# Causal linear attention followed by a routed mixture-of-experts layer

A Trainium2 kernel in raw Bass, and a series of changes to it. Each change is traced through the code, then its result is given.

The kernel normalises tokens, runs causal linear attention over 16 quads of four token tiles (`NQ` = 16, `HALF` = 4, `NCH` = 8), and routes each token to one of `E` = 8 experts. PE projects, transposes and multiplies into PSUM banks, ACT and DVE empty them, Pool masks scores and scatters routed rows to `slots_d`, and SP loads tokens and weights and stores attention results. Finished chunks of `tokens` and the tiles of `xT` are reused for biases and expert weights. A second phase loads 71 slots through 16 buffers, runs each through its expert, and Pool adds the results to the output by indirect DMA. Named semaphores, raised by the producing instruction and awaited by count, order all engines and DMAs.

## The inputs

The reference program's inputs, by name, type and shape:

~~~text
L0_attn_x: float32 [8, 1024, 128]
L0_attn_W_qkv: float32 [128, 384]
L0_attn_W_o: float32 [128, 128]
L0_ffn_centroids: float32 [8, 128]
L0_ffn_ln_g: float32 [8, 128]
L0_ffn_ln_b: float32 [8, 128]
L0_ffn_w1: float32 [8, 512, 128]
L0_ffn_b1: float32 [8, 512]
L0_ffn_w2: float32 [8, 128, 512]
L0_ffn_b2: float32 [8, 128]
~~~

## The kernel

This version passes the check below. Parts that the changes do not touch are left out, as marked.

~~~python
import concourse.bass as bass
from concourse import mybir
from contextlib import ExitStack
F32, BF16 = mybir.dt.float32, mybir.dt.bfloat16
I32, U32 = mybir.dt.int32, mybir.dt.uint32
ALU = mybir.AluOpType
ACT = mybir.ActivationFunctionType
AX = mybir.AxisListType.X
def reach(eng, sem, value):
    if value > 0:
        eng.wait_ge(sem, value)
def moe_attention_kernel(nc, x, w_qkv, w_o, centroids, ln_g, ln_b, w1, b1, w2, b2, out):
    B, L, D = x.shape
    E, F, _ = w1.shape
    P = 128
    H = 16
    DK = D // H
    NCH = L // P
    NT = B * NCH
    NTOK = B * L
    HALF = B // 2
    NQ = NT // HALF
    G = 4
    J = H // G
    FC = F // P
    NS = NT + E - 1
    ROW = D + 4
    RING = 8
    ROUNDS = (NS + RING - 1) // RING
    DEEP = 16
    EPS = 1e-5
    BATCH = G * HALF
    NB = NT // BATCH
    CH = 64
    NC = P // CH
    PAIRS = J // 2
    LATE = 9
    RT = 72
    assert RT >= NTOK // P + 1
    PAIR = 2
    NH = NT // PAIR
    ROUTED = LATE * HALF // PAIR
    STEPS = [(0, 0, B // 2), (0, B // 2, B)] + [(c, 0, B) for c in range(1, NCH)]
    RAW = 3
    x_v = x.rearrange("b (c p) d -> p c b d", p=P)
    slots_d = nc.dram_tensor("slots_d", ((E * RT + 1) * P, ROW), F32, kind="Internal").ap()
# ... lines 47 to 50 left out
    with ctx:
        def sb(name, shape, dt=F32):
            return ctx.enter_context(nc.sbuf_tensor(name, shape, dt))
        def sem(name):
            return ctx.enter_context(nc.semaphore(name))
        S = {}
        def s(name):
            if name not in S:
                S[name] = sem(name)
            return S[name]
        def bcast(v, axis, n):
            shape = list(v.shape)
            return v.unsqueeze(axis).to_broadcast(shape[:axis] + [n] + shape[axis:])
        WE = F + FC * D
        CW = B * D
        tokens = sb("tokens", [P, NCH * CW])
        xin = tokens[:, :].rearrange("p (c b d) -> p c b d", c=NCH, b=B)
        b2b = tokens[:, 0:E * D].rearrange("p (e d) -> p e d", d=D)
        lbb = tokens[:, CW:CW + E * D].rearrange("p (e d) -> p e d", d=D)
        ws = tokens[:, 2 * CW:2 * CW + 3 * WE].rearrange("p (a w) -> p a w", a=3)
        WSC = 2 + (3 * WE + CW - 1) // CW
        assert E * D <= CW and WSC <= NCH - 1
        rows = sb("rows", [P, NT, ROW])
        xT = sb("xT", [P, NT, P])
        wts = xT[:, :, :].rearrange("p t k -> p (t k)")
# ... lines 76 to 84 left out
        NSM = E * FC + 3 * E
# ... lines 86 to 104 left out
        TW = NC * PAIRS * CH
        pr = sb("pr", [P, 2, G, PAIR * TW])
        y = sb("y", [P, 2, HALF * P])
        SW = J * DK
        GW = 64
# ... lines 110 to 140 left out
        tmp_nt2 = sb("tmp_nt2", [P, NT])
        top = sb("top", [P, NT])
        pos_i = sb("pos_i", [P, NT], I32)
        eid_i = sb("eid_i", [P, NS + RING], I32)
        place = sb("place", [P, NS + 1])
        place_i = sb("place_i", [P, NS + 1], I32)
        xs = rows[:, 0:DEEP, :]
        empty = sb("empty", [P, ROW])
        xss = wide[:, 0:2 * D].rearrange("p (a d) -> p a d", a=2)
        xsT = wide[:, 2 * D:4 * D].rearrange("p (a d) -> p a d", a=2)
        assert NS * E >= 4 * D
        room = qx[:, :, :, :, :].rearrange("p a i j t -> p (a i j t)")
        ht = room[:, 0:2 * F].rearrange("p (a f) -> p a f", a=2)
        ye = room[:, 2 * F:2 * F + DEEP * D].rearrange("p (k d) -> p k d", d=D)
        yb = room[:, 2 * F + DEEP * D:2 * F + DEEP * D + 2 * D].rearrange("p (a d) -> p a d", a=2)
        BANK = 512
        sc = ctx.enter_context(nc.psum_tensor("sc", [P, G * BANK], F32))
        SC = [sc[:, g * BANK:(g + 1) * BANK] for g in range(G)]
        banks = [ctx.enter_context(nc.psum_tensor(f"bank{i}", [P, BANK], F32)) for i in range(4)]
        FA, FB, Y = banks[0], banks[1], banks[2:4]
        RANK = HALF * GW
        def own_columns(up, par, c):
            v = vz[CH * up:CH * (up + 1), par, c, 0, 0, 0, 2 * DK * up:2 * DK * up + DK]
            return bass.AP(tensor=vz, offset=v.offset,
                           ap=[[2 * NC * HALF * G * PAIRS * SW, CH], [PAIRS * SW, HALF * G], [SW + DK, PAIRS], [1, DK]])
        def values_of(up, c):
            return vp[CH * c:CH * (c + 1), :].rearrange("p (q j d) -> p q j d", j=J, d=DK)[:, :, 2 * up:2 * up + 2, :]
        def by_act(h):
            return 1 if h < ROUTED else 0
        def inner(k):
            return SC[2 + k % 2] if k else FA
        def out_early(n):
            return n % 2 == 1 and n < 9
        block = ctx.enter_context(nc.Block())
        def expert_registers(eng):
            return [eng.alloc_register(f"expert{j}") for j in range(RING + 4)]
        def load_experts(eng, regs, i):
            eng.load(regs, eid_i[0:1, RING * i:RING * i + RING + 4])
            return [eng.snap(r, min_val=0, max_val=E - 1) for r in regs]
        @block.sync
        def _(sp):
            def load_tokens(c):
                sp.dma_start(xin[:, c, :, :], x_v[:, c, :, :]).then_inc(s(f"x_in{c + 1}"), 16)
            def load_w1(e):
                reach(sp, s("w1_ps"), e - RAW + 1)
                reach(sp, s("b1_fold"), e - RAW + 1)
                sp.dma_start(w1raw[:, e % RAW, :, :], w1.rearrange("e (c p) d -> p e c d", p=P)[:, e, :, :])\
                  .then_inc(s(f"w_in{e % RAW}"), 16)
            def load_w2(e):
                reach(sp, s("w2_ps"), e - RAW + 1)
                sp.dma_start(w2raw[:, e % RAW, :], w2.rearrange("e d f -> d e f")[:, e, :])\
                  .then_inc(s(f"w_in{e % RAW}"), 16)
            def fill_tails():
                sp.wait_ge(s("zero_ready"), 2)
                sp.dma_start(slots_d[E * RT * P:(E * RT + 1) * P, :], empty[:, :]).then_inc(s("tails"), 16)
                sp.wait_ge(s("tail_ready"), 1)
                regs = [sp.alloc_register(f"tail{e}") for e in range(E)]
                sp.load(regs, tail_i[0:1, 0:E])
                for e in range(E):
                    row = sp.snap(regs[e], min_val=0, max_val=((E - 1) * RT + RT - 1) * P)
                    sp.dma_start(slots_d[bass.ds(row, P), :], empty[:, :]).then_inc(s("tails"), 16)
            for st, (c, lo, hi) in enumerate(STEPS[:2]):
                sp.dma_start(xin[:, c, lo:hi, :], x_v[:, c, lo:hi, :]).then_inc(s(f"x_in{st}"), 16)
# ... lines 204 to 212 left out
            def store_quad(n):
                c, half = n // 2, n % 2
                sp.wait_ge(s("res_ready"), n + 1)
                sp.dma_start(out_v[:, c, half * HALF:(half + 1) * HALF, :], xin[:, c, half * HALF:(half + 1) * HALF, :])\
                  .then_inc(s(f"attn_out{half}"), 16)
            def stored(quads):
                for half in range(2):
                    sp.wait_ge(s(f"attn_out{half}"), 16 * ((quads + 1 - half) // 2))
            for n in range(NQ - 1):
                e = n - 5 if 5 <= n < 5 + RAW else n - 9 + RAW if n >= 9 and n - 9 + RAW < E else None
                sp.wait_ge(s("kT_ps"), n + 2)
                if n + 4 < NCH:
                    load_tokens(n + 4)
                if n == 6:
                    stored(n - 1)
                    sp.dma_start(lbb, ln_b.partition_broadcast(P)).then_inc(s("lb_in"), 16)
                if n == 8:
                    stored(n - 1)
                    sp.dma_start(b2b, b2.partition_broadcast(P)).then_inc(s("b2_in"), 16)
                if e is not None:
                    load_w1(e)
# ... lines 234 to 243 left out
            def load_slots(i):
                last = min(RING, NS - RING * i)
                sp.load(tiles[0:last], place_i[0:1, RING * i:RING * i + last])
                for j in range(last):
                    k = RING * i + j
                    a = k % DEEP
                    tile = sp.snap(tiles[j], min_val=0, max_val=E * RT)
                    reach(sp, s(f"out_done{a}"), 16 * (k // DEEP))
                    sp.dma_start(xs[:, a, :], slots_v[:, bass.ds(tile, 1), :]).then_inc(s(f"se_in{a}"), 16)
            sp.wait_ge(s("eid_ready"), 1)
            sp.wait_ge(s("tails"), 16 * (E + 1))
            for a in range(2):
                sp.wait_ge(s(f"scattered{a}"), 16 * NT // 2)
            load_slots(0)
            store_quad(NQ - 2)
# ... lines 259 to 261 left out
            for a in range(DEEP):
                sp.wait_ge(s(f"out_done{a}"), 16 * ((NS - a + DEEP - 1) // DEEP))
        @block.gpsimd
        def _(pool):
            pool.memset(ident[:, :], 0.0).then_inc(s("pool_c"), 1)
            pool.memset(causal[:, :], 1.0).then_inc(s("pool_c"), 1)
            pool.memset(headmask[:, :], 1.0).then_inc(s("pool_c"), 1)
            pool.memset(ones_v[:, :], 1.0).then_inc(s("pool_c"), 1)
            pool.memset(empty[:, :], 0.0).then_inc(s("zero_ready"), 1)
            pool.wait_ge(s("pool_c"), 4)
            pool.affine_select(out=ident[:, :], in_=ident[:, :], compare_op=ALU.not_equal, fill=1.0, base=0,
# ... lines 273 to 285 left out
            pool.iota(iot_i[:, :], [[1, NS]], base=0, channel_multiplier=0).then_inc(s("pool_m"), 1)
            pool.iota(id_i[:, :].rearrange("p (c b) -> p c b", b=B), [[P, NCH], [L, B]], base=0,
                      channel_multiplier=1).then_inc(s("pool_m"), 1)
            pool.iota(tail0_i[:, :], [[RT * P, E]], base=0, channel_multiplier=0).then_inc(s("pool_m"), 1)
            pool.wait_ge(s("zero_ready"), 1)
            pool.memset(empty[:, D + 2:D + 3].bitcast(I32), NTOK).then_inc(s("zero_ready"), 1)
            pool.wait_ge(s("pool_m"), 8)
            pool.wait_ge(s("lnx_dve"), 2)
            for c in range(NC):
                pool.memset(vz[:, 1, c, :, :, :, :], 0.0).then_inc(s("vz_zero1"), 1)
            pool.wait_ge(s("vz_zero1"), NC)
            sent = [0]
            def ln_norm(st, tiles):
# ... lines 299 to 305 left out
            def values_own(n):
                pool.wait_ge(s("v_sb"), n + 1)
                reach(pool, s("av_ps"), 2 * (n - 1))
                if n == 0:
                    pool.wait_ge(s("vz_zero0"), NC)
                reach(pool, s("pr_even"), min(2 * n, ROUTED))
                for a in range(2):
                    reach(pool, s(f"scattered{a}"), 16 * ((sent[0] + 1 - a) // 2))
                pool.tensor_copy(own_columns(0, n % 2, 0), values_of(0, 0))
                pool.tensor_copy(own_columns(1, n % 2, 1), values_of(1, 1)).then_inc(s("vz_own"), 1)
                pool.wait_ge(s("vz_own"), n + 1)
            def mask_scores(h):
                pool.wait_ge(s("se_sb"), h + 1)
                pv = pr[:, h % 2, 0, :].rearrange("p (j t) -> p j t", t=CH)
                pool.tensor_tensor(pv, pv, bcast(causal[:, :], 1, PAIR * TW // CH), ALU.mult).then_inc(s("pr_even"), 1)
            def send_rows(count):
                for t in range(sent[0], min(NT, sent[0] + count)):
                    if t % BATCH == 0:
                        pool.wait_ge(s("route_done"), t // BATCH + 1)
                        pool.wait_ge(s("rows_done"), t // BATCH + 1)
                    pool.indirect_dma_start(slots_d, bass.IndirectOffsetOnAxis(ap=pos_i[:, t:t + 1], axis=0),
                                            rows[:, t, :], None)\
                        .then_inc(s(f"scattered{t % 2}"), 16)
                    sent[0] = t + 1
            def state_middle(n):
# ... lines 331 to 335 left out
                else:
                    pool.tensor_tensor(smid[:, :, :], state[:, half * HALF:(half + 1) * HALF, :], dstate[:, 0, :, :],
                                       ALU.add).then_inc(s("smid_ready"), 1)
            def state_end(n):
                half = n % 2
# ... lines 341 to 343 left out
                pool.tensor_tensor(state[:, half * HALF:(half + 1) * HALF, :], smid[:, :, :], dstate[:, 1, :, :],
                                   ALU.add).then_inc(s("state_ready"), 1)
            values_own(0)
            for h in range(ROUTED):
                n = h // 2
                mask_scores(h)
                if h % 2 == 0:
# ... lines 351 to 357 left out
                    else:
                        pool.wait_ge(s("q_ps"), n + 2)
                        send_rows(1)
                else:
                    if n + 1 >= NCH:
                        send_rows(1)
                    if n + 1 < LATE:
                        values_own(n + 1)
                    if n >= 3:
                        send_rows(2)
            for h in range(ROUTED, NH):
                n = h // 2
                pool.wait_ge(s("sc_ps"), h + 1)
                send_rows(1)
                if h % 2 == 0:
                    pool.wait_ge(s("av_ps"), h)
                    send_rows(1)
                    if n + 1 < NQ:
                        pool.wait_ge(s("q_ps"), n + 2)
                        send_rows(1)
                elif n + 1 < NQ:
                    pool.wait_ge(s("v_ps"), n + 2)
                    send_rows(1)
                    pool.wait_ge(s("out_ps"), n)
                    send_rows(1)
                    pool.wait_ge(s("w2_ps"), n - 6)
                    send_rows(1)
            assert sent[0] == NT
            for half in range(2):
                pool.wait_ge(s(f"attn_out{half}"), 16 * NCH)
            def scatter_out(k):
                a = k % DEEP
                pool.wait_ge(s("ye_ready"), k + 1)
                pool.indirect_dma_start(out_rows,
                                        bass.IndirectOffsetOnAxis(ap=xs[:, a, D + 2:D + 3].bitcast(U32), axis=0),
                                        ye[:, a, :], None, bounds_check=NTOK - 1, oob_is_err=False,
                                        compute_op=ALU.add).then_inc(s(f"out_done{a}"), 16)
            for k in range(NS):
                scatter_out(k)
        @block.scalar
        def _(act):
            def ln_root(st):
                c, lo, hi = STEPS[st]
                act.wait_ge(s("mv_ready"), st + 1)
                if c >= 2:
                    act.wait_ge(s("rstd_ready"), c)
                nc.scalar.activation(std[:, c % 2, lo:hi], mv[:, c * B + lo:c * B + hi, 1], ACT.Sqrt, bias=eps[:, 0:1])\
                    .then_inc(s("std_ready"), 1)
# ... lines 406 to 413 left out
            def xT_copy(u, bank):
                act.wait_ge(s("xT_ps"), u + 1)
                nc.scalar.activation(xT[:, HALF * u:HALF * (u + 1), :],
                                     bank[:, :].rearrange("p (i t) -> p i t", t=P), ACT.Copy).then_inc(s("xT_sb"), 1)
            def affT_copy(b):
                act.wait_ge(s("affT_ps"), b + 1)
                reach(act, s("aff_ps"), b)
                nc.scalar.activation(affT[:, :], Y[0][:, :], ACT.Copy).then_inc(s("affT_sb"), 1)
            def q_expand(n, j):
                if j == 0:
                    act.wait_ge(s("q_ps"), n + 1)
                    reach(act, s("sc_ps"), 2 * (n - 1))
                ins = nc.scalar.activation(qx[:, n % 2, :, j, :], FA[:, :].rearrange("p (i t) -> p i t", t=P), ACT.Copy,
# ... lines 427 to 429 left out
            def q_copy(n):
                reach(act, s("inter_ps"), n - 1)
                nc.scalar.activation(qT[:, n % 2, :], FA[:, :], ACT.Copy).then_inc(s("qT_sb"), 1)
            def k_square(n):
                act.wait_ge(s("kn_sb"), n + 1)
                reach(act, s("kvar_ready"), n)
                nc.scalar.activation(sq[:, :], kn[:, n % 2, :], ACT.Square).then_inc(s("sq_ready"), 1)
            def k_root(n):
                act.wait_ge(s("kvar_ready"), n + 1)
                reach(act, s("krs_ready"), n)
                nc.scalar.activation(kstd[:, :], kvar[:, :], ACT.Sqrt, scale=1.0 / DK, bias=eps[:, 0:1])\
                    .then_inc(s("kstd_ready"), 1)
            def second_root(b):
                act.wait_ge(s("var2_ready"), b + 1)
                tiles = slice(b * BATCH, (b + 1) * BATCH)
                nc.scalar.activation(tmp_nt2[:, tiles], tmp_nt[:, tiles], ACT.Sqrt, bias=eps[:, 0:1])\
                    .then_inc(s("std2_ready"), 1)
            def score_copy(h):
                act.wait_ge(s("sc_ps"), h + 1)
                reach(act, s("av_ps"), h - 1)
                nc.scalar.activation(pr[:, h % 2, 0, :], SC[0], ACT.Copy).then_inc(s("se_sb"), 1)
            def values_own(n):
                act.wait_ge(s("v_sb"), n + 1)
                reach(act, s("av_ps"), 2 * (n - 1))
                nc.scalar.activation(own_columns(0, n % 2, 0), values_of(0, 0), ACT.Copy)
                nc.scalar.activation(own_columns(1, n % 2, 1), values_of(1, 1), ACT.Copy).then_inc(s("vz_own"), 1)
            def values_across(n):
                act.wait_ge(s("v_sb"), n + 1)
                if n < 2:
                    act.wait_ge(s(f"vz_zero{n}"), NC)
                reach(act, s("av_ps"), 2 * (n - 1))
                nc.scalar.activation(own_columns(0, n % 2, 1), values_of(0, 1), ACT.Copy)
                nc.scalar.activation(own_columns(1, n % 2, 0), values_of(1, 0), ACT.Copy).then_inc(s("vz_across"), 1)
            def small_copy():
                act.wait_ge(s("small_ps"), 1)
                nc.scalar.activation(smallT[:, 0:NSM], Y[1][:, 0:NSM], ACT.Copy).then_inc(s("small_sb"), 1)
            def kT_copy(n):
                act.wait_ge(s("kT_ps"), n + 1)
                reach(act, s("sc_ps"), 2 * (n - 1))
                nc.scalar.activation(kT[:, n % 2, :], FB[:, :], ACT.Copy).then_inc(s("kT_sb"), 1)
            def kn_copy(n):
                act.wait_ge(s("kn_ps"), n + 1)
                reach(act, s("ds_ps"), n - 1)
                nc.scalar.activation(kn[:, n % 2, :], FB[:, :], ACT.Copy).then_inc(s("kn_sb"), 1)
            def y_copy(n):
                act.wait_ge(s("av_ps"), 2 * n + 2)
                reach(act, s("out_ps"), n - 1)
                nc.scalar.activation(y[:, n % 2, :], Y[n % 2][:, :], ACT.Copy).then_inc(s("y_sb"), 1)
            def w1_copy(e):
                act.wait_ge(s("w1_ps"), e + 1)
                nc.scalar.activation(wts[:, WE * e:WE * e + F], FA[:, :], ACT.Copy, scale=gT[:, e:e + 1])\
                    .then_inc(s("w1_sb"), 1)
            def w2_copy(e):
                act.wait_ge(s("w2_ps"), e + 1)
                act.wait_ge(s("v_ps"), 2 * e + 2)
                nc.scalar.activation(wts[:, WE * e + F:WE * (e + 1)], FB[:, :], ACT.Copy).then_inc(s("w2_sb"), 1)
            act.wait_ge(s("eps_ready"), 1)
            nc.scalar.activation(junk[:, :], eps[:, :], ACT.Sqrt)
            ln_root(0)
            ln_norm(0, (0, 1))
            ln_root(1)
            xT_copy(0, SC[0])
# ... lines 492 to 545 left out
            def se_xT(k):
                act.wait_ge(s("sex_ps"), k + 1)
                reach(act, s("h_ps"), k - 1)
                nc.scalar.activation(xsT[:, k % 2, :], SC[k % 2][:, 0:P], ACT.Copy).then_inc(s("sex_sb"), 1)
            def se_xT_first():
                act.wait_ge(s("sex_ps"), 2)
                nc.scalar.activation(xsT[:, :, :], FB[:, 0:2 * P].rearrange("p (a t) -> p a t", t=P), ACT.Copy)\
                    .then_inc(s("sex_sb"), 2)
# ... lines 554 to 589 left out
        def _(dve):
            chain = [0]
            def link(ins):
                chain[0] += 1
                ins.then_inc(s("dve_chain"), 1)
                dve.wait_ge(s("dve_chain"), chain[0])
# ... lines 596 to 610 left out
            def ln_stats(st, tiles):
                c, lo, hi = STEPS[st]
                dve.wait_ge(s(f"x_in{st}"), 16)
                for b in tiles:
                    last = nc.vector.bn_stats(stats[:, c % 2, b, :], xin[:, c, b, :])
                if tiles[-1] == hi - 1:
                    last.then_inc(s("stats_done"), 1)
# ... lines 618 to 623 left out
            def ln_inverse(st):
                c, lo, hi = STEPS[st]
                dve.wait_ge(s("std_ready"), st + 1)
                nc.vector.reciprocal(rstd[:, c * B + lo:c * B + hi], std[:, c % 2, lo:hi]).then_inc(s("rstd_ready"), 1)
                dve.wait_ge(s("rstd_ready"), st + 1)
            def ln_shift(st):
                c, lo, hi = STEPS[st]
                nc.vector.scalar_tensor_tensor(out=nmr[:, c * B + lo:c * B + hi], in0=mv[:, c * B + lo:c * B + hi, 0],
                                               scalar=-1.0, in1=rstd[:, c * B + lo:c * B + hi], op0=ALU.mult,
                                               op1=ALU.mult).then_inc(s("nmr_ready"), 1)
# ... lines 634 to 660 left out
            def kT_copy(n):
                dve.wait_ge(s("kT_ps"), n + 1)
                reach(dve, s("sc_ps"), 2 * (n - 1))
                nc.vector.tensor_copy(kT[:, n % 2, :], FB[:, :]).then_inc(s("kT_sb"), 1)
            def kn_copy(n):
                dve.wait_ge(s("kn_ps"), n + 1)
                reach(dve, s("ds_ps"), n - 1)
                nc.vector.tensor_copy(kn[:, n % 2, :], FB[:, :]).then_inc(s("kn_sb"), 1)
            def k_var(n):
                dve.wait_ge(s("sq_ready"), n + 1)
                nc.vector.tensor_reduce(out=kvar[:, :], in_=sq[:, :].rearrange("p (h d) -> p h d", d=DK), axis=AX,
                                        op=ALU.add).then_inc(s("kvar_ready"), 1)
            def k_rstd(n):
                dve.wait_ge(s("kstd_ready"), n + 1)
                nc.vector.reciprocal(krs[:, :], kstd[:, :]).then_inc(s("krs_ready"), 1)
            def v_scale(n, bank):
# ... lines 677 to 681 left out
                nc.vector.tensor_tensor(vp[:, :].rearrange("p (q d) -> p q d", d=DK),
                                        bank[:, :].rearrange("p (q d) -> p q d", d=DK), bcast(krs[:, :], 2, DK),
                                        ALU.mult).then_inc(s("v_sb"), 1)
            def score_mask(h):
                dve.wait_ge(s("sc_ps"), h + 1)
                reach(dve, s("av_ps"), h - 1)
                a = by_act(h)
                for b in range(PAIR if h == NH - 1 else 1):
                    w = slice(b * TW, (b + 1) * TW) if h == NH - 1 else slice(0, PAIR * TW)
                    j = (w.stop - w.start) // CH
                    nc.vector.tensor_tensor(pr[:, h % 2, a:G, w].rearrange("p g (j t) -> p g j t", t=CH),
                                            sc[:, a * BANK:G * BANK].rearrange("p (g w) -> p g w", w=BANK)[:, :, w]
                                            .rearrange("p g (j t) -> p g j t", t=CH),
                                            bcast(bcast(causal[:, :], 1, j), 1, G - a), ALU.mult).then_inc(s("so_sb"), 1)
            def dstate_first(n):
                dve.wait_ge(s("ds_ps"), n + 1)
                reach(dve, s("smid_ready"), n)
                nc.vector.tensor_tensor(dstate[:, 0, :, :], Y[n % 2][:, 0:HALF * GW].rearrange("p (i k) -> p i k", k=GW),
                                        bcast(smask[:, :], 1, HALF), ALU.mult).then_inc(s("dsta_sb"), 1)
            def dstate_second(n):
                reach(dve, s("state_ready"), n)
                nc.vector.tensor_tensor(dstate[:, 1, :, :], FA[:, 0:HALF * GW].rearrange("p (i k) -> p i k", k=GW),
                                        bcast(smask[:, :], 1, HALF), ALU.mult).then_inc(s("dstb_sb"), 1)
            def state_steps(n):
                st = state[:, (n % 2) * HALF:(n % 2 + 1) * HALF, :]
                dve.wait_ge(s("dsta_sb"), n + 1)
                reach(dve, s("inter_ps"), n)
                nc.vector.tensor_tensor(smid[:, :, :], st, dstate[:, 0, :, :], ALU.add).then_inc(s("smid_ready"), 1)
                if n < NQ - 2:
                    dve.wait_ge(s("smid_ready"), n + 1)
                    dve.wait_ge(s("dstb_sb"), n + 1)
                    reach(dve, s("intera_ps"), n - 1)
                    nc.vector.tensor_tensor(st, smid[:, :, :], dstate[:, 1, :, :], ALU.add).then_inc(s("state_ready"), 1)
            def result(n):
                half = n % 2
                dve.wait_ge(s("out_ps"), n + 1)
                x_rows = xin[:, n // 2, half * HALF:(half + 1) * HALF, :]
                nc.vector.tensor_tensor(x_rows, Y[half][:, :].rearrange("p (i d) -> p i d", d=D), x_rows, ALU.add)\
                    .then_inc(s("res_ready"), 1)
            def b1_fold(e):
                dve.wait_ge(s("w1_ps"), e + 1)
                dve.wait_ge(s("lb_in"), 16)
                for c in range(FC):
                    last = nc.vector.scalar_tensor_tensor(out=w1raw[:, e % RAW, c, :], in0=w1raw[:, e % RAW, c, :], scalar=1.0,
                                                          in1=lbb[:, e, :], op0=ALU.mult, op1=ALU.mult,
                                                          accum_out=fold[:, c:c + 1])
                link(last)
                nc.vector.tensor_tensor(b1T[:, e * FC:(e + 1) * FC], smallT[:, e * FC:(e + 1) * FC], fold[:, :],
                                        ALU.add).then_inc(s("b1_fold"), 1)
            def over_e(v):
                return bcast(v, 2, E)
            def over_t(v, n=NT):
                return bcast(v, 1, n)
            def aff_copy(b):
                dve.wait_ge(s("aff_ps"), b + 1)
                nc.vector.tensor_copy(aff[:, b * BATCH:(b + 1) * BATCH, :].rearrange("p (g i) e -> p i g e", g=G),
                                      Y[0][:, :].rearrange("p (i g r) -> p i g r", i=HALF, g=G)[:, :, :, 0:E])\
                    .then_inc(s("aff_sb"), 1)
# ... lines 740 to 772 left out
            def second_rstd(b):
                tiles = slice(b * BATCH, (b + 1) * BATCH)
                dve.wait_ge(s("std2_ready"), b + 1)
                nc.vector.reciprocal(rows[:, tiles, D], tmp_nt2[:, tiles]).then_inc(s("rows_done"), 1)
            def ranks(b):
# ... lines 778 to 780 left out
                nc.vector.tensor_tensor(rank[:, :, :], FA[:, RANK:RANK + BATCH * E].rearrange("p (t e) -> p t e", e=E),
                                        ohb[:, b * BATCH:(b + 1) * BATCH, :], ALU.mult).then_inc(s("rank_sb"), 1)
            def places(b):
                tiles = slice(b * BATCH, (b + 1) * BATCH)
# ... lines 785 to 787 left out
            def tiles_of_experts():
                nc.vector.scalar_tensor_tensor(out=tail_i[:, :], in0=cnt_i[:, :], scalar=float(1 - P), in1=tail0_i[:, :],
                                               op0=ALU.add, op1=ALU.add).then_inc(s("tail_ready"), 1)
                dve.wait_ge(s("tail_ready"), 1)
                link(nc.vector.tensor_scalar(cnt_i[:, :], cnt_i[:, :], 7, None, ALU.arith_shift_right))
# ... lines 793 to 796 left out
            def slots_begun():
                link(nc.vector.tensor_scalar(cnt[:, 0, :], cnt[:, 0, :], -1.0, float(RT), ALU.mult, ALU.add))
                link(nc.vector.tensor_tensor(eidf, over_t(cnt[:, 1, :], NS), bcast(iotk[:, :], 2, E), ALU.is_le))
            def experts_of_slots():
                link(nc.vector.tensor_reduce(out=place[:, 0:NS], in_=eidf, axis=AX, op=ALU.add))
                link(nc.vector.tensor_scalar(eid_i[:, 2:NS + 2], place[:, 0:NS], float(E - 1), None, ALU.min))
            def places_of_slots():
                link(nc.vector.tensor_tensor(eidf, eidf, over_t(cnt[:, 0, :], NS), ALU.mult))
# ... lines 805 to 809 left out
            def se_scale(k):
                a = k % DEEP
                dve.wait_ge(s(f"se_in{a}"), 16 * (k // DEEP + 1))
                reach(dve, s("sex_ps"), k - 1)
                nc.vector.tensor_scalar(xss[:, k % 2, :], xs[:, a, 0:D], xs[:, a, D:D + 1], None, ALU.mult)\
                    .then_inc(s("xss_ready"), 1)
            def se_weights(k, e):
                reach(dve, s("d_ps"), k - 2)
                nc.vector.tensor_copy(ws[:, k % 3, :], wts[:, bass.ds(e * WE, WE)]).then_inc(s("ws_ready"), 1)
            def se_shift(k, e):
                a = k % DEEP
                reach(dve, s("ye_ready"), k - 1)
                dve.wait_ge(s("gates"), k // RING + 1)
                nc.vector.scalar_tensor_tensor(out=yb[:, k % 2, :], in0=b2b[:, e, :], scalar=xs[:, a, D + 1:D + 2],
                                               in1=xs[:, a, 0:D], op0=ALU.mult, op1=ALU.add).then_inc(s("yb_ready"), 1)
            def se_result(k):
                a = k % DEEP
                reach(dve, s(f"out_done{a}"), 16 * (k // DEEP))
                dve.wait_ge(s("yb_ready"), k + 1)
                dve.wait_ge(s("d_ps"), k + 1)
                nc.vector.scalar_tensor_tensor(out=ye[:, a, :], in0=banks[k % 2][:, 0:D],
                                               scalar=xs[:, a, D + 1:D + 2], in1=yb[:, k % 2, :], op0=ALU.mult,
                                               op1=ALU.add).then_inc(s("ye_ready"), 1)
            kT_copy(0)
            ln_stats(2, range(4))
            kn_copy(0)
            ln_stats(2, range(4, B))
            k_var(0)
            ln_moments(2)
            k_rstd(0)
# ... lines 840 to 843 left out
            for h in range(NH):
                n = h // 2
                more = n + 1 < NQ
                norm = n + 1 < NCH
                stat = n + 2 < NCH
                if h % 2 == 0:
                    if n == NQ - 1:
                        b1_fold(E - 1)
                        dstate_first(n)
                        score_mask(h)
                    else:
                        score_mask(h)
                        dstate_first(n)
                    if n < NQ - 2:
                        dstate_second(n)
                    if n in (3, 5, 7, 9):
                        ranks(n // 2 - 1)
                    if n >= LATE:
                        state_steps(n)
# ... lines 863 to 881 left out
                    if n == LATE + 4:
                        slots_placed()
                    if n and out_early(n):
                        result(n - 1)
                    if n >= 8 and n + 1 < NQ:
                        b1_fold(n - 8)
                else:
                    if more:
                        k_var(n + 1)
                    score_mask(h)
                    if more:
                        k_rstd(n + 1)
                        v_scale(n + 1, FB)
                    if n == NQ - 1:
                        dve.wait_ge(s("w1_sb"), E)
                        dve.wait_ge(s("w2_sb"), E)
                        for half in range(2):
                            dve.wait_ge(s(f"attn_out{half}"), 16 * WSC)
# ... lines 900 to 921 left out
            result(NQ - 1)
            dve.wait_ge(s("sc_ps"), NH)
            dve.wait_ge(s("b2_in"), 16)
            for i in range(ROUNDS):
                if i:
                    e = load_experts(dve, regs, i)
                for a in range(min(RING, NS - RING * i)):
                    k = RING * i + a
                    if k + 3 < NS:
                        se_scale(k + 3)
                    se_shift(k, e[a + 2])
                    if k > 0:
                        se_result(k - 1)
# ... lines 935 to 938 left out
        def _(pe):
            mm = nc.tensor.matmul
            pe.wait_ge(s("ident_ready"), 1)
            def keep_busy(count):
                for _ in range(count):
                    nc.tensor.transpose(SC[3][:, 0:P], ident[:, :], ident[:, :])
            keep_busy(22)
            def small_transpose():
                pe.wait_ge(s("small_in"), 64)
                nc.tensor.transpose(Y[1][:, 0:NSM], small[:, :], ident[0:NSM, 0:NSM]).then_inc(s("small_ps"), 1)
            def x_transpose(u, bank):
                pe.wait_ge(s("lnx_act") if u < 2 else s("lnx_pool"), u + 1 if u < 2 else u - 1)
                if u >= 2 and u % 2:
                    pe.wait_ge(s("lnx_act"), u // 2 + 2)
                if u < 2 or u % 2:
                    pe.wait_ge(s("lnx_dve"), u + 1 if u < 2 else u // 2 + 2)
                for i in range(HALF):
                    last = nc.tensor.transpose(bank[:, i * P:(i + 1) * P], rows[:, HALF * u + i, 0:D], ident[:, :])
                last.then_inc(s("xT_ps"), 1)
            def affinities(b):
                n = 2 * b + 1
                pe.wait_ge(s("res_ready"), n)
                pe.wait_ge(s("xT_sb"), HALF * (b + 1))
                pe.wait_ge(s("small_sb"), 2)
                for g in range(G):
# ... lines 964 to 967 left out
            def affinities_back(b):
                pe.wait_ge(s("affT_sb"), b + 1)
                for i in range(HALF):
                    last = nc.tensor.transpose(Y[0][:, i * P:(i + 1) * P], affT[:, i * P:(i + 1) * P], ident[:, :])
                last.then_inc(s("aff_ps"), 1)
            def first_left(n):
                pe.wait_ge(s("xT_sb") if n + 1 < NCH else s("w1_sb"), 2 * n + 3 if n + 1 < NCH else n - 6)
            def second_left(n):
                pe.wait_ge(s("xT_sb") if n + 1 < NCH else s("w2_sb"), 2 * n + 4 if n + 1 < NCH else n - 6)
            def q_project(n):
                if n:
                    pe.wait_ge(s("dstb_sb"), min(n, NQ - 2))
                if n in (4, 6, 8, 10):
                    pe.wait_ge(s("rank_sb"), n // 2 - 1)
                mm(FA[:, :], wqkv[:, 0:D], xT[:, HALF * n:HALF * (n + 1), :].rearrange("p i t -> p (i t)"), start=True,
                   stop=True).then_inc(s("q_ps"), 1)
            def kT_project(n):
                if n == 1:
                    pe.wait_ge(s("kn_sb"), 1)
                elif n:
                    second_left(n - 2)
                pe.wait_ge(s("xT_sb"), n + 1)
                mm(FB[:, :], wqkv[:, D:2 * D], xT[:, HALF * n:HALF * (n + 1), :].rearrange("p i t -> p (i t)"), start=True,
                   stop=True).then_inc(s("kT_ps"), 1)
# ... lines 992 to 999 left out
                for i in range(HALF):
                    last = mm(bank[:, i * D:(i + 1) * D], xT[:, HALF * n + i, :], wqkv[:, 2 * D:3 * D], start=True, stop=True)
                last.then_inc(s("v_ps"), 1)
            def w1_transpose(e):
                pe.wait_ge(s(f"w_in{e % RAW}"), 32 * (e // RAW + 1))
                for c in range(FC):
                    last = nc.tensor.transpose(FA[:, c * P:(c + 1) * P], w1raw[:, e % RAW, c, :], ident[:, :])
                last.then_inc(s("w1_ps"), 1)
            def w2_transpose(e):
                for c in range(FC):
                    last = nc.tensor.transpose(FB[:, c * P:(c + 1) * P], w2raw[:, e % RAW, c * P:(c + 1) * P], ident[:, :])
                last.then_inc(s("w2_ps"), 1)
            def state_step(n):
                pe.wait_ge(s("kn_sb"), n + 1)
                pe.wait_ge(s("v_sb"), n + 1)
                bank_y_free(n)
                if n == 0:
                    pe.wait_ge(s("qT_sb"), 1)
                    pe.wait_ge(s("xT_sb"), 2)
                else:
                    first_left(n - 1)
                if n == 1:
                    pe.wait_ge(s("small_sb"), 2)
                if n in (3, 5, 7, 9):
                    rank_tokens(n // 2 - 1)
                for i in range(HALF):
                    for a in range(P // GW):
                        for c, bank in ((0, Y[n % 2]), (1, FA))[:2 if n < NQ - 2 else 1]:
                            r, k = slice(CH * c, CH * (c + 1)), slice(i * D + GW * a, i * D + GW * (a + 1))
                            last = mm(bank[GW * a:GW * (a + 1), i * GW:(i + 1) * GW], kn[r, n % 2, k], vp[r, k], start=True,
                                      stop=True)
                last.then_inc(s("ds_ps"), 1)
# ... lines 1032 to 1050 left out
            def bank_y_free(n):
                reach(pe, s("res_ready"), n - 1)
                if n % 2 == 0 and 2 <= n <= 8:
                    pe.wait_ge(s("aff_sb"), n // 2)
            def inter_first(n):
                half = n % 2
                if n >= 2:
                    pe.wait_ge(s("dsta_sb"), n + 1)
                    pe.wait_ge(s("state_ready"), n - 1)
                    pe.wait_ge(s("qT_sb"), n + 1)
                    for i in range(HALF):
                        for a in range(P // GW):
# ... lines 1063 to 1098 left out
            def output(n):
                pe.wait_ge(s("y_sb"), n + 1)
                for i in range(HALF):
                    last = mm(Y[n % 2][:, i * D:(i + 1) * D], y[:, n % 2, i * P:(i + 1) * P], wo[:, :], start=True, stop=True)
                last.then_inc(s("out_ps"), 1)
# ... lines 1104 to 1116 left out
            pe.wait_ge(s("wqkv_in"), 16)
            pe.wait_ge(s("xT_sb"), 1)
            q_project(0)
            pe.wait_ge(s("wqkv_ready"), 1)
# ... lines 1121 to 1125 left out
            for h in range(NH):
# ... lines 1127 to 1143 left out
                else:
# ... lines 1145 to 1147 left out
                    if more:
                        v_project(n + 1, FB)
                    inter_second(n)
                    if n and not out_early(n):
                        output(n - 1)
                    if more:
                        pe.wait_ge(s("qT_sb"), n + 2)
                    if norm:
                        x_transpose(2 * n + 2, FA)
                    elif n - 7 < E:
                        w1_transpose(n - 7)
                    if more:
                        pe.wait_ge(s("v_sb"), n + 2)
                    if norm:
                        x_transpose(2 * n + 3, FB)
                    elif n - 7 < E:
                        w2_transpose(n - 7)
                    if n < 8 and n % 2 == 1:
                        affinities_back(n // 2)
                    if n == 0:
                        small_transpose()
            def se_trans(k):
                pe.wait_ge(s("xss_ready"), k + 1)
                reach(pe, s("sex_sb"), k - 1)
                to = SC[k % 2][:, 0:P] if k > 1 else FB[:, k * P:(k + 1) * P]
                nc.tensor.transpose(to, xss[:, k % 2, :], ident[:, :]).then_inc(s("sex_ps"), 1)
            def se_up(k):
                pe.wait_ge(s("sex_sb"), k + 1)
# ... lines 1176 to 1188 left out
            products(NH - 1)
            pe.wait_ge(s("w2_sb"), E)
            se_trans(0)
            se_trans(1)
            output(NQ - 1)
            pe.wait_ge(s("w1_sb"), E)
            se_up(0)
            pe.wait_ge(s("se_sb"), ROUTED)
# ... lines 1197 to 1205 left out
_INS = ["L0_attn_x", "L0_attn_W_qkv", "L0_attn_W_o", "L0_ffn_centroids", "L0_ffn_ln_g", "L0_ffn_ln_b", "L0_ffn_w1",
        "L0_ffn_b1", "L0_ffn_w2", "L0_ffn_b2"]
def kernel(**inputs):
# ... lines 1209 to 1214 left out
    for name in _INS:
        a = _np.ascontiguousarray(inputs[name])
        arrays[f"in_{name}_dram"] = a
        args.append(nc.dram_tensor(f"in_{name}_dram", a.shape, _mybir.dt.from_np(a.dtype), kind="ExternalInput").ap())
    args.append(nc.dram_tensor("out_dram", inputs["L0_attn_x"].shape, _mybir.dt.from_np(_np.dtype("float32")),
# ... lines 1220 to 1224 left out
~~~

## The check

Each version is built for the chip and then run in the instruction-level simulator with its race detector on. The run must end, and the outputs must be finite and agree with the reference within bounds. A version can fail by a data race (a PSUM bank conflict among them), a semaphore race, a deadlock, NaN or inf, wrong values, a read of memory that it has not written, or a refusal by the build. The simulator fills memory that was never written with NaN and refuses most reads of bytes that still belong to an earlier tile.

## Change 1, to the kernel above

~~~diff
--- before.py
+++ after.py
@@ -65,8 +65,8 @@
         CW = B * D
         tokens = sb("tokens", [P, NCH * CW])
         xin = tokens[:, :].rearrange("p (c b d) -> p c b d", c=NCH, b=B)
-        b2b = tokens[:, 0:E * D].rearrange("p (e d) -> p e d", d=D)
-        lbb = tokens[:, CW:CW + E * D].rearrange("p (e d) -> p e d", d=D)
+        lbb = tokens[:, 0:E * D].rearrange("p (e d) -> p e d", d=D)
+        b2b = tokens[:, CW:CW + E * D].rearrange("p (e d) -> p e d", d=D)
         ws = tokens[:, 2 * CW:2 * CW + 3 * WE].rearrange("p (a w) -> p a w", a=3)
         WSC = 2 + (3 * WE + CW - 1) // CW
         assert E * D <= CW and WSC <= NCH - 1
@@ -372,16 +372,18 @@
                 if h % 2 == 0:
                     pool.wait_ge(s("av_ps"), h)
                     send_rows(1)
-                    if n + 1 < NQ:
-                        pool.wait_ge(s("q_ps"), n + 2)
+                    pool.wait_ge(s("q_ps"), n + 2)
+                    send_rows(1)
+                else:
+                    if n == NQ - 2:
                         send_rows(1)
-                elif n + 1 < NQ:
                     pool.wait_ge(s("v_ps"), n + 2)
                     send_rows(1)
                     pool.wait_ge(s("out_ps"), n)
                     send_rows(1)
-                    pool.wait_ge(s("w2_ps"), n - 6)
-                    send_rows(1)
+                    if n < NQ - 2:
+                        pool.wait_ge(s("w2_ps"), n - 6)
+                        send_rows(1)
             assert sent[0] == NT
             for half in range(2):
                 pool.wait_ge(s(f"attn_out{half}"), 16 * NCH)
@@ -477,12 +479,12 @@
                 nc.scalar.activation(y[:, n % 2, :], Y[n % 2][:, :], ACT.Copy).then_inc(s("y_sb"), 1)
             def w1_copy(e):
                 act.wait_ge(s("w1_ps"), e + 1)
-                nc.scalar.activation(wts[:, WE * e:WE * e + F], FA[:, :], ACT.Copy, scale=gT[:, e:e + 1])\
+                nc.scalar.activation(wts[:, WE * e:WE * e + F], FB[:, :], ACT.Copy, scale=gT[:, e:e + 1])\
                     .then_inc(s("w1_sb"), 1)
             def w2_copy(e):
                 act.wait_ge(s("w2_ps"), e + 1)
                 act.wait_ge(s("v_ps"), 2 * e + 2)
-                nc.scalar.activation(wts[:, WE * e + F:WE * (e + 1)], FB[:, :], ACT.Copy).then_inc(s("w2_sb"), 1)
+                nc.scalar.activation(wts[:, WE * e + F:WE * (e + 1)], FA[:, :], ACT.Copy).then_inc(s("w2_sb"), 1)
             act.wait_ge(s("eps_ready"), 1)
             nc.scalar.activation(junk[:, :], eps[:, :], ACT.Sqrt)
             ln_root(0)
@@ -719,10 +721,11 @@
                 nc.vector.tensor_tensor(x_rows, Y[half][:, :].rearrange("p (i d) -> p i d", d=D), x_rows, ALU.add)\
                     .then_inc(s("res_ready"), 1)
             def b1_fold(e):
-                dve.wait_ge(s("w1_ps"), e + 1)
+                dve.wait_ge(s(f"w_in{e % RAW}"), 32 * (e // RAW + 1))
                 dve.wait_ge(s("lb_in"), 16)
+                reach(dve, s("b1_fold"), e)
                 for c in range(FC):
-                    last = nc.vector.scalar_tensor_tensor(out=w1raw[:, e % RAW, c, :], in0=w1raw[:, e % RAW, c, :], scalar=1.0,
+                    last = nc.vector.scalar_tensor_tensor(out=affT[:, c * P:(c + 1) * P], in0=w1raw[:, e % RAW, c, :], scalar=1.0,
                                                           in1=lbb[:, e, :], op0=ALU.mult, op1=ALU.mult,
                                                           accum_out=fold[:, c:c + 1])
                 link(last)
@@ -847,13 +850,8 @@
                 norm = n + 1 < NCH
                 stat = n + 2 < NCH
                 if h % 2 == 0:
-                    if n == NQ - 1:
-                        b1_fold(E - 1)
-                        dstate_first(n)
-                        score_mask(h)
-                    else:
-                        score_mask(h)
-                        dstate_first(n)
+                    score_mask(h)
+                    dstate_first(n)
                     if n < NQ - 2:
                         dstate_second(n)
                     if n in (3, 5, 7, 9):
@@ -885,6 +883,8 @@
                         result(n - 1)
                     if n >= 8 and n + 1 < NQ:
                         b1_fold(n - 8)
+                    if n == NQ - 2:
+                        b1_fold(E - 1)
                 else:
                     if more:
                         k_var(n + 1)
@@ -971,9 +971,9 @@
                     last = nc.tensor.transpose(Y[0][:, i * P:(i + 1) * P], affT[:, i * P:(i + 1) * P], ident[:, :])
                 last.then_inc(s("aff_ps"), 1)
             def first_left(n):
-                pe.wait_ge(s("xT_sb") if n + 1 < NCH else s("w1_sb"), 2 * n + 3 if n + 1 < NCH else n - 6)
+                pe.wait_ge(s("xT_sb") if n + 1 < NCH else s("w2_sb"), 2 * n + 3 if n + 1 < NCH else n - 6)
             def second_left(n):
-                pe.wait_ge(s("xT_sb") if n + 1 < NCH else s("w2_sb"), 2 * n + 4 if n + 1 < NCH else n - 6)
+                pe.wait_ge(s("xT_sb") if n + 1 < NCH else s("w1_sb"), 2 * n + 4 if n + 1 < NCH else n - 6)
             def q_project(n):
                 if n:
                     pe.wait_ge(s("dstb_sb"), min(n, NQ - 2))
@@ -1003,11 +1003,11 @@
             def w1_transpose(e):
                 pe.wait_ge(s(f"w_in{e % RAW}"), 32 * (e // RAW + 1))
                 for c in range(FC):
-                    last = nc.tensor.transpose(FA[:, c * P:(c + 1) * P], w1raw[:, e % RAW, c, :], ident[:, :])
+                    last = nc.tensor.transpose(FB[:, c * P:(c + 1) * P], w1raw[:, e % RAW, c, :], ident[:, :])
                 last.then_inc(s("w1_ps"), 1)
             def w2_transpose(e):
                 for c in range(FC):
-                    last = nc.tensor.transpose(FB[:, c * P:(c + 1) * P], w2raw[:, e % RAW, c * P:(c + 1) * P], ident[:, :])
+                    last = nc.tensor.transpose(FA[:, c * P:(c + 1) * P], w2raw[:, e % RAW, c * P:(c + 1) * P], ident[:, :])
                 last.then_inc(s("w2_ps"), 1)
             def state_step(n):
                 pe.wait_ge(s("kn_sb"), n + 1)
@@ -1151,13 +1151,13 @@
                     if n and not out_early(n):
                         output(n - 1)
                     if more:
-                        pe.wait_ge(s("qT_sb"), n + 2)
+                        pe.wait_ge(s("qT_sb" if norm else "v_sb"), n + 2)
                     if norm:
                         x_transpose(2 * n + 2, FA)
                     elif n - 7 < E:
                         w1_transpose(n - 7)
                     if more:
-                        pe.wait_ge(s("v_sb"), n + 2)
+                        pe.wait_ge(s("v_sb" if norm else "qT_sb"), n + 2)
                     if norm:
                         x_transpose(2 * n + 3, FB)
                     elif n - 7 < E:
~~~

The change swaps the places of `lbb` and `b2b` and the banks of the two weight transposes, gives `b1_fold` `affT` as scratch, and reorders Pool's late `send_rows` calls. Two things are to be checked: whether `q_ps` and `v_ps` reach every count that Pool's late loop waits for, and whether `affT` has no reader left when `b1_fold` writes it.

`q_project(n)` raises `q_ps` by one for each of the `NQ` = 16 groups of four tiles in `xT`, so the count ends at 16; `v_project` raises `v_ps` once per group too. Pool's loop `for h in range(ROUTED, NH)` runs h from 18 to 31, so n reaches 15. At h = 30 the now unconditional `pool.wait_ge(s("q_ps"), n + 2)` asks for 17, and Pool stops there. The `v_ps` wait for 17 at h = 31 is a second fault, later on the same queue.

`scatter_out(0)` stands behind that wait, so `out_done0` stays 0. SP's `load_slots` needs 16 on it before loading slot 16, so `se_in0` stays at 16. DVE's `se_scale(16)` needs 32 there, and PE's `se_trans(16)` needs `xss_ready` at 17, which that `se_scale` would give.

`affT` is last read by `affinities_back(3)`. The first `b1_fold`, at n = 8, follows `dstate_first(8)`, which waits for `ds_ps` at 9; `state_step(8)` waits for `aff_sb` at 4, and `aff_copy(3)` for `aff_ps` at 4. No reader is left there, but the run cannot end.

Verdict: it deadlocks.

Result: the version deadlocked.

~~~text
DeadlockException: Deadlock detected!
simulate(): machine quiescent with 5 timeline(s) still parked — deadlock:
  Core 0: PL is stuck at I-1288 (EventSemaphore, just after kernel.py:326): q_ps (Sem184) is 16 and must be >= 17. Everything found on this core that adds to it has run; PE I-11003 (Matmult, kernel.py:982) is the last in program order.
  Core 0: DVE is stuck at I-6167 (EventSemaphore, just before kernel.py:817): se_in0 (Sem132) is 16 and must be >= 32. SP I-352 (DMACopy, kernel.py:252) would add 16, but comes 1 instruction after I-12498, where SP is stuck; 3 more instructions would add to it.
[cut]
~~~

## Change 2, to the kernel above

This one passes the check and is taken as given; a later change starts from it.

~~~diff
--- before.py
+++ after.py
@@ -65,8 +65,8 @@
         CW = B * D
         tokens = sb("tokens", [P, NCH * CW])
         xin = tokens[:, :].rearrange("p (c b d) -> p c b d", c=NCH, b=B)
-        b2b = tokens[:, 0:E * D].rearrange("p (e d) -> p e d", d=D)
-        lbb = tokens[:, CW:CW + E * D].rearrange("p (e d) -> p e d", d=D)
+        lbb = tokens[:, 0:E * D].rearrange("p (e d) -> p e d", d=D)
+        b2b = tokens[:, CW:CW + E * D].rearrange("p (e d) -> p e d", d=D)
         ws = tokens[:, 2 * CW:2 * CW + 3 * WE].rearrange("p (a w) -> p a w", a=3)
         WSC = 2 + (3 * WE + CW - 1) // CW
         assert E * D <= CW and WSC <= NCH - 1
@@ -223,7 +223,7 @@
                 sp.wait_ge(s("kT_ps"), n + 2)
                 if n + 4 < NCH:
                     load_tokens(n + 4)
-                if n == 6:
+                if n == 4:
                     stored(n - 1)
                     sp.dma_start(lbb, ln_b.partition_broadcast(P)).then_inc(s("lb_in"), 16)
                 if n == 8:
@@ -364,9 +364,11 @@
                     if n + 1 < LATE:
                         values_own(n + 1)
                     if n >= 3:
-                        send_rows(2)
+                        send_rows(3 if n == 8 else 2)
             for h in range(ROUTED, NH):
                 n = h // 2
+                if n + 1 == NQ:
+                    break
                 pool.wait_ge(s("sc_ps"), h + 1)
                 send_rows(1)
                 if h % 2 == 0:
@@ -477,12 +479,12 @@
                 nc.scalar.activation(y[:, n % 2, :], Y[n % 2][:, :], ACT.Copy).then_inc(s("y_sb"), 1)
             def w1_copy(e):
                 act.wait_ge(s("w1_ps"), e + 1)
-                nc.scalar.activation(wts[:, WE * e:WE * e + F], FA[:, :], ACT.Copy, scale=gT[:, e:e + 1])\
+                nc.scalar.activation(wts[:, WE * e:WE * e + F], FB[:, :], ACT.Copy, scale=gT[:, e:e + 1])\
                     .then_inc(s("w1_sb"), 1)
             def w2_copy(e):
                 act.wait_ge(s("w2_ps"), e + 1)
                 act.wait_ge(s("v_ps"), 2 * e + 2)
-                nc.scalar.activation(wts[:, WE * e + F:WE * (e + 1)], FB[:, :], ACT.Copy).then_inc(s("w2_sb"), 1)
+                nc.scalar.activation(wts[:, WE * e + F:WE * (e + 1)], FA[:, :], ACT.Copy).then_inc(s("w2_sb"), 1)
             act.wait_ge(s("eps_ready"), 1)
             nc.scalar.activation(junk[:, :], eps[:, :], ACT.Sqrt)
             ln_root(0)
@@ -719,10 +721,11 @@
                 nc.vector.tensor_tensor(x_rows, Y[half][:, :].rearrange("p (i d) -> p i d", d=D), x_rows, ALU.add)\
                     .then_inc(s("res_ready"), 1)
             def b1_fold(e):
-                dve.wait_ge(s("w1_ps"), e + 1)
+                dve.wait_ge(s(f"w_in{e % RAW}"), 32 * (e // RAW + 1))
                 dve.wait_ge(s("lb_in"), 16)
+                reach(dve, s("b1_fold"), e)
                 for c in range(FC):
-                    last = nc.vector.scalar_tensor_tensor(out=w1raw[:, e % RAW, c, :], in0=w1raw[:, e % RAW, c, :], scalar=1.0,
+                    last = nc.vector.scalar_tensor_tensor(out=affT[:, c * P:(c + 1) * P], in0=w1raw[:, e % RAW, c, :], scalar=1.0,
                                                           in1=lbb[:, e, :], op0=ALU.mult, op1=ALU.mult,
                                                           accum_out=fold[:, c:c + 1])
                 link(last)
@@ -847,13 +850,8 @@
                 norm = n + 1 < NCH
                 stat = n + 2 < NCH
                 if h % 2 == 0:
-                    if n == NQ - 1:
-                        b1_fold(E - 1)
-                        dstate_first(n)
-                        score_mask(h)
-                    else:
-                        score_mask(h)
-                        dstate_first(n)
+                    score_mask(h)
+                    dstate_first(n)
                     if n < NQ - 2:
                         dstate_second(n)
                     if n in (3, 5, 7, 9):
@@ -885,6 +883,8 @@
                         result(n - 1)
                     if n >= 8 and n + 1 < NQ:
                         b1_fold(n - 8)
+                    if n == NQ - 2:
+                        b1_fold(E - 1)
                 else:
                     if more:
                         k_var(n + 1)
@@ -971,9 +971,9 @@
                     last = nc.tensor.transpose(Y[0][:, i * P:(i + 1) * P], affT[:, i * P:(i + 1) * P], ident[:, :])
                 last.then_inc(s("aff_ps"), 1)
             def first_left(n):
-                pe.wait_ge(s("xT_sb") if n + 1 < NCH else s("w1_sb"), 2 * n + 3 if n + 1 < NCH else n - 6)
+                pe.wait_ge(s("xT_sb") if n + 1 < NCH else s("w2_sb"), 2 * n + 3 if n + 1 < NCH else n - 6)
             def second_left(n):
-                pe.wait_ge(s("xT_sb") if n + 1 < NCH else s("w2_sb"), 2 * n + 4 if n + 1 < NCH else n - 6)
+                pe.wait_ge(s("xT_sb") if n + 1 < NCH else s("w1_sb"), 2 * n + 4 if n + 1 < NCH else n - 6)
             def q_project(n):
                 if n:
                     pe.wait_ge(s("dstb_sb"), min(n, NQ - 2))
@@ -1003,11 +1003,11 @@
             def w1_transpose(e):
                 pe.wait_ge(s(f"w_in{e % RAW}"), 32 * (e // RAW + 1))
                 for c in range(FC):
-                    last = nc.tensor.transpose(FA[:, c * P:(c + 1) * P], w1raw[:, e % RAW, c, :], ident[:, :])
+                    last = nc.tensor.transpose(FB[:, c * P:(c + 1) * P], w1raw[:, e % RAW, c, :], ident[:, :])
                 last.then_inc(s("w1_ps"), 1)
             def w2_transpose(e):
                 for c in range(FC):
-                    last = nc.tensor.transpose(FB[:, c * P:(c + 1) * P], w2raw[:, e % RAW, c * P:(c + 1) * P], ident[:, :])
+                    last = nc.tensor.transpose(FA[:, c * P:(c + 1) * P], w2raw[:, e % RAW, c * P:(c + 1) * P], ident[:, :])
                 last.then_inc(s("w2_ps"), 1)
             def state_step(n):
                 pe.wait_ge(s("kn_sb"), n + 1)
@@ -1151,13 +1151,13 @@
                     if n and not out_early(n):
                         output(n - 1)
                     if more:
-                        pe.wait_ge(s("qT_sb"), n + 2)
+                        pe.wait_ge(s("qT_sb" if norm else "v_sb"), n + 2)
                     if norm:
                         x_transpose(2 * n + 2, FA)
                     elif n - 7 < E:
                         w1_transpose(n - 7)
                     if more:
-                        pe.wait_ge(s("v_sb"), n + 2)
+                        pe.wait_ge(s("v_sb" if norm else "qT_sb"), n + 2)
                     if norm:
                         x_transpose(2 * n + 3, FB)
                     elif n - 7 < E:
~~~

## Change 3, on top of change 2

~~~diff
--- before.py
+++ after.py
@@ -374,16 +374,18 @@
                 if h % 2 == 0:
                     pool.wait_ge(s("av_ps"), h)
                     send_rows(1)
-                    if n + 1 < NQ:
-                        pool.wait_ge(s("q_ps"), n + 2)
+                    pool.wait_ge(s("q_ps"), n + 2)
+                    send_rows(1)
+                else:
+                    if n == NQ - 2:
                         send_rows(1)
-                elif n + 1 < NQ:
                     pool.wait_ge(s("v_ps"), n + 2)
                     send_rows(1)
                     pool.wait_ge(s("out_ps"), n)
                     send_rows(1)
-                    pool.wait_ge(s("w2_ps"), n - 6)
-                    send_rows(1)
+                    if n < NQ - 2:
+                        pool.wait_ge(s("w2_ps"), n - 6)
+                        send_rows(1)
             assert sent[0] == NT
             for half in range(2):
                 pool.wait_ge(s(f"attn_out{half}"), 16 * NCH)
~~~

The change makes Pool's late `q_ps` and `v_ps` waits unconditional and, at `n == NQ - 2`, replaces the `w2_ps` wait and its send with an earlier send. Two things are to be checked: whether every count of `q_ps` and `v_ps` waited for in that loop is reached, and whether the `send_rows` calls still bring `sent[0]` to `NT`.

`q_project` raises `q_ps` once for each of the 16 quads, and `v_project` raises `v_ps` once for each, so both end at 16. In the version it starts from, the late loop leaves at `if n + 1 == NQ:`, so n runs only from 9 to 14. The waits for n + 2 therefore ask for 11 to 16, all of which are reached. In these trips `n + 1 < NQ` was always true, so dropping that condition adds no wait.

For n = 9 to 13 an even h sends three rows and an odd h four: after `sc_ps`, `v_ps`, `out_ps` and `w2_ps`. At n = 14 the odd h sends after `sc_ps`, once more at once, then after `v_ps` and `out_ps`: again four. Six trips of seven calls make 42, the number that already satisfied `assert sent[0] == NT`.

The moved send reads `rows[:, t, :]` and `pos_i[:, t:t + 1]`. Their readiness is `rows_done` and `route_done`, which `send_rows` awaits itself at the start of each batch; the dropped wait for `w2_ps` at 8 guarded neither tensor.

Verdict: it passes the check.

Result: the version passed the check.

## Change 4, on top of change 3

~~~diff
--- before.py
+++ after.py
@@ -65,8 +65,8 @@
         CW = B * D
         tokens = sb("tokens", [P, NCH * CW])
         xin = tokens[:, :].rearrange("p (c b d) -> p c b d", c=NCH, b=B)
-        lbb = tokens[:, 0:E * D].rearrange("p (e d) -> p e d", d=D)
-        b2b = tokens[:, CW:CW + E * D].rearrange("p (e d) -> p e d", d=D)
+        b2b = tokens[:, 0:E * D].rearrange("p (e d) -> p e d", d=D)
+        lbb = tokens[:, CW:CW + E * D].rearrange("p (e d) -> p e d", d=D)
         ws = tokens[:, 2 * CW:2 * CW + 3 * WE].rearrange("p (a w) -> p a w", a=3)
         WSC = 2 + (3 * WE + CW - 1) // CW
         assert E * D <= CW and WSC <= NCH - 1
~~~

The change exchanges the places of `lbb` and `b2b` in `tokens`, so that `b2b` takes chunk 0 and `lbb` chunk 1, with their load points unchanged. Two things are to be checked: whether `stored(3)` at `n == 4` covers every store from the columns under `lbb`, and whether `stored(7)` at `n == 8` covers every store from those under `b2b`.

`lbb` is now `tokens[:, CW:CW + E * D]`, columns 1024 to 2047, which is all of chunk 1 of `xin`. `store_quad(n)` stores chunk n // 2, so chunk 1 belongs to quads 2 and 3. At n == 4 SP calls `stored(3)`, which asks for 32 on `attn_out0` (quads 0 and 2) and 16 on `attn_out1` (quad 1), then starts the DMA into `lbb`. Quad 3 is not covered.

`result(3)` reads and writes `xin[:, 1, 4:8, :]`, the upper 512 columns of `lbb`, after waiting only for `out_ps` at 4; `lb_in` is awaited in `b1_fold`, first called at n = 8. SP's waits at n == 4 are `kT_ps` at 6 and the three stores, which need `res_ready` at 3, while `result(3)` raises it to 4. The DMA's write and this read have no order, so the residual can be taken from `ln_b`. `store_quad(3)` is exposed too, but waits for `res_ready` at 4, so `result(3)` meets the race first.

`b2b` in chunk 0 needs quads 0 and 1; `stored(7)` asks for 64 and 48, which covers both.

Verdict: it fails with a data race.

Result: the version failed with a data race.

~~~text
RaceCondition: Single-core race (core 0)
READ(tokens) without proper synchronization with prior op WRITE(tokens) that updates lb_in to 16, but this READ only waited on lb_in >= 0. The prior op is SDMA packets on HWDGE queue of SP (qSPDynamicHW) engines 0,1,2,3,4,5,6,7,8,9,10,11,12,13,14,15 (#18 on engine 0).
Prior Instruction I-84 :  SP DMACopy wait:S[attn_out1]>=16 out=[dt.float32@tokens_set+1024:[[8192, 128], [1, 1024]]] in=[dt.float32@in_L0_ffn_ln_b_dram_set:[[0, 128], [1, 1024]]] queue=qSPDynamicHW mode=Copy oob_is_err=True cce_op=AluOpType.bypass single_packet=False ant_dge_precooked=True  update:S[lb_in]+=16
[cut]
~~~
